# A change to a kernel

A Trainium2 kernel in raw Bass. Each change is traced through the code before it is run; then its result is given, and at the end why.

## The kernel

This version passes the check below. Parts that the changes do not touch are left out, as marked.

~~~python
from contextlib import ExitStack
import numpy as np
import concourse.bass as bass
from concourse import mybir
F32 = mybir.dt.float32
BF16 = mybir.dt.bfloat16
ALU = mybir.AluOpType
ACT = mybir.ActivationFunctionType
FREE = mybir.AxisListType.X
P = 128
D = 256
DC = D // P
L = 64
LK = 96
EPS = 1e-5
BANK = 512
HALF = P // 2
KV0, G0, HD0 = 8, 4, 8
H0 = KV0 * G0
J0 = KV0 // 2
H1, HD1 = 16, 16
H1M = H1 // 2
# ... lines 23 to 30 stand in the diff
E, HID = 8, 128
NE = E + 1
GROUPS = ((8, 1), (0, 4), (4, 4))
HF = 1024
FC = HF // P
ROUND = 12582912.0
MASK = -3.0e38
SMALL_RING, BIG_RING = 4, 2
PARTS = {
    "S1": (1, "f1_scale", 1, 1), "S2": (0, "f2_scale", 1, 1),
    "A1": (0, "qTA", 1, 1),
    "A2.0": (1, "nmA", 4, 1), "A2.1": (1, "nmA", 4, 2), "A2.2": (1, "nmA", 4, 3),
    "A2.3": (1, "nmA", 4, 4), "A3": (0, "mTA", 1, 1), "A4.0": (1, "PA", 4, 1), "A4.1": (1, "PA", 4, 2),
    "A4.2": (1, "PA", 4, 3), "A4.3": (1, "PA", 4, 4), "A5.0": (0, "OA", 2, 1), "A5.1": (0, "OA", 2, 2),
    "A6.0": (0, "oA", 2, 1), "A6.1": (0, "oA", 2, 2),
    "B1": (0, "xTB", 1, 1), "B2": (1, "vB", 3, 1), "B3": (1, "vB", 3, 2), "B4": (1, "vB", 3, 3),
    "B5.0": (0, "hTB", 3, 1), "B5.1": (0, "hTB", 3, 2), "B5.2": (0, "hTB", 3, 3), "B6": (0, "x2_done", 1, 1),
    "C1": (0, "xTC", 1, 1), "C2.0": (0, "qTC", 1, 1), "C2.1": (0, "VC", 1, 1), "C4.0": (1, "nmC", 2, 1),
    "C4.1": (1, "nmC", 2, 2), "C5": (0, "mTC", 1, 1), "C6.0": (1, "PC", 2, 1), "C6.1": (1, "PC", 2, 2),
    "C7": (0, "OC", 1, 1), "C8": (0, "oC", 1, 1), "C9": (0, "oTC", 1, 1), "C10": (0, "x3_done", 1, 1),
    "D1": (0, "yT", 1, 1), "D2": (1, "z", 1, 1), "D3": (0, "gT", 1, 1), "D4": (0, "y2", 1, 1),
# ... lines 52 to 73 stand in the diff
SETUP_SLOT = 0
SETUP_SLOTS = {"S1": (SETUP_SLOT,), "S2": (SETUP_SLOT,)}
CHAIN = {
    "dve": {"S1": 3, "S2": 3, "A0": 1, "B0": 1, "B2": 10, "B3": 1, "B4": 1, "C0": 1, "D0": 1, "DX": 5, "D2c": 3},
    "pool": {"A0": 1, "B0": 1, "C0": 1, "D0": 1, "A1": 3, "A2": 1, "C4": 1, "C2.0": 3, "C2.1": 3, "K": 3},
}
def parsed(text):
    for word in text.split():
        part, _, lag = word.partition("/")
        yield part, int(lag or 0)
PROGRAM = {engine: list(parsed(text)) for engine, text in PROGRAMS.items()}
LAST_LAG = max(lag for program in PROGRAM.values() for _, lag in program)
def active(part, n, tiles, lag):
    if part == "K":
        return n * KCHUNK < tiles
    if part in SETUP_SLOTS:
        return n in SETUP_SLOTS[part]
    return 0 <= n - lag < tiles
def ring_uses(tiles, which, size):
    at, order = {}, []
    for n in range(tiles + LAST_LAG):
        for part, lag in PROGRAM["tensor"]:
            if active(part, n, tiles, lag) and PARTS[part][0] == which:
                at[n - lag, part] = (len(order), order[-size] if len(order) >= size else None)
                order.append((n - lag, part))
    return at
# ... lines 100 to 105 stand in the diff
        def sem(name):
            return ctx.enter_context(nc.semaphore(name))
        big = [ctx.enter_context(nc.psum_tensor(f"big{i}", [P, 2 * BANK], F32)) for i in range(BIG_RING)]
        small = [ctx.enter_context(nc.psum_tensor(f"small{i}", [P, BANK], F32)) for i in range(SMALL_RING)]
        rings = (small, big)
        full = [[sem(f"{name}{i}_full") for i in range(len(ring))] for name, ring in zip(("small", "big"), rings)]
# ... lines 112 to 117 stand in the diff
        half = sb("minus_half", [P, 1])
        round_to = sb("round_to", [P, 1])
        w_ab = [sb(f"w{n}T", [P, DC, E * HID]) for n in (1, 3)]
        w_sg = sb("sw1T_gateT", [P, DC, HID + E])
        w_s3 = sb("sw3T", [P, DC, HID])
        w_2 = sb("w2T", [P, NE, D])
        w_q = sb("WqT", [P, DC, D])
        w_kv = sb("WkvT", [LK, 2 * D])
        w_o = sb("WoutT", [P, DC, D])
        f1q = sb("f1q", [P, DC, HF], BF16)
        f2q = sb("f2q", [P, FC, D], BF16)
        f1s = sb("f1_scale", [P, HF])
        f2s = sb("f2_scale", [P, D])
        def two(name, shape, dt=F32):
            return [sb(f"{name}_{u}", shape, dt) for u in range(2)]
        X = sb("x", [P, TILES, D])
        cT = two("ctxT", [LK, P])
        stats = {s: sb(f"stats{s}", [P, 6]) for s in "ABCD"}
        mv = {s: sb(f"mean_var{s}", [P, 2]) for s in "ABCD"}
        var = {s: sb(f"var{s}", [P, 1]) for s in "ABCD"}
# ... lines 138 to 147 stand in the diff
        mTA = sb("neg_maxT_A", [2 * H0, P], BF16)
        VA = two("VA", [P, KV0, SLOT])
        PA = sb("PA", [P, H0, P])
        OA = sb("OA", [P, 2, BANK])
        rlA = sb("rlA", [P, 2, H0 // 2])
        oA = sb("oA", [P, D])
        xTB = sb("xTB", [P, DC, P])
        eB = sb("gate_exp", [P, E])
        rt = {n: sb(f"route_{n}", [P, E]) for n in ("den", "score", "v", "rank", "sel", "half", "c")}
        gt = sb("gt", [P, E, E])
        eq = sb("eq", [P, E, E])
        tB = sb("tB", [P, NE * HID])
        uB = tB
        vB = sb("vB", [P, NE * HID])
        hB = vB
        hTB = sb("hTB", [P, NE, P])
# ... lines 164 to 171 stand in the diff
        nm2C = sb("neg_max2C", [P, 2, H1], BF16)
# ... lines 173 to 178 stand in the diff
        oTC = sb("oTC", [P, DC, P])
        qs1 = sb("qscale1", [P, 3])
        qs2 = two("qscale2", [P, 3])
        yq = sb("yq", [P, D], BF16)
        yT = sb("yT", [P, DC, P], BF16)
        zbuf = sb("z", [P, 2, HF])
        tbuf = sb("th", [P, 2, HF])
        g2 = sb("g2", [P, HF])
        y2 = sb("y2", [P, D])
        gq_words, gT_words = sb("gq", [P, HF // 2]), sb("gT", [P, HF // 2])
        gq = gq_words[:].bitcast(BF16)
        gT = gT_words[:].bitcast(BF16).rearrange("p (k t) -> p k t", t=P)
        ksrc, krest = gq_words[0:L, :], gT_words[0:L, :]
        z, zz, inner, th = zbuf[:, 0, :], zbuf[:, 1, :], tbuf[:, 0, :], tbuf[:, 1, :]
        f1, f1a = zbuf, tbuf
        f2, f2a = (x[:].rearrange("p c (k d) -> p (c k) d", d=D) for x in (zbuf, tbuf))
# ... lines 195 to 206 stand in the diff
        chain_sem = {(e, s): sem(f"{e}_step_{s}") for e in CHAIN for s in CHAIN[e]}
        pool_fill, dve_set = sem("pool_fill"), sem("dve_set")
        class Slot:
            def __init__(self, eng, n, part, lag):
                self.eng, self.n, self.part, self.tile = eng, n, part, n - lag
            def wait(self, name, t, per_tile=1, k=None):
                self.eng.wait_ge(S[name], t * per_tile + (per_tile if k is None else k))
            def before(self, name, t, per_tile=1):
                if t > 0:
                    self.eng.wait_ge(S[name], t * per_tile)
            def landed(self, name, t, times=1):
                self.eng.wait_ge(S[f"{name}{t % 2}"], 16 * times * (t // 2 + 1))
# ... lines 219 to 234 left out
        class Chain:
# ... lines 236 to 238 left out
            def __call__(self, slot, t, ins, wait=True):
                part = slot.part
                ins.then_inc(chain_sem[self.kind, part], 1)
# ... lines 242 to 244 left out
        def walk(eng, engine, parts):
            for n in range(slots):
                for part, lag in PROGRAM[engine]:
                    if active(part, n, TILES, lag):
                        name, _, j = part.partition(".")
                        slot = Slot(eng, n, part, lag)
                        parts[name](slot, slot.tile, slot.tile % 2, *([int(j)] if j else []))
        block = ctx.enter_context(nc.Block())
        @block.sync
        def _(sp):
            def load_x(t):
                sp.dma_start(X[:, t, :], a["x"][t]).then_inc(S[f"x_in{t % 2}"], 16)
            def load_v(t):
                sp.dma_start(VA[t % 2][:, :, 0:HD0], a["ctx"][t].rearrange("p (h d) -> p h d", d=HD0))\
                    .then_inc(S[f"v_in{t % 2}"], 16)
            def load_k(i):
                sp.dma_start(ksrc, a["ctxK"][:, i * KCHUNK * P:(i + 1) * KCHUNK * P]).then_inc(S["ksrc_in"], 16)
            def load_weights():
                sp.dma_start(bias[:], a["bias"].unsqueeze(0).broadcast_to([P, E])).then_inc(S["bias_in"], 16)
                for c in range(DC):
                    sp.dma_start(w_sg[:, c, 0:HID], a["sw1T"][c]).then_inc(w_in["B"], 16)
                    sp.dma_start(w_sg[:, c, HID:HID + E], a["gateT"][c]).then_inc(w_in["B"], 16)
                    sp.dma_start(w_s3[:, c, :], a["sw3T"][c]).then_inc(w_in["B"], 16)
                    sp.dma_start(w_ab[0][:, c, :], a["w1T"][c]).then_inc(w_in["B"], 16)
                    sp.dma_start(w_ab[1][:, c, :], a["w3T"][c]).then_inc(w_in["B"], 16)
                sp.dma_start(w_2[:, 0:E, :], a["w2T"].rearrange("e h d -> h e d")).then_inc(w_in["B"], 16)
                sp.dma_start(w_2[:, E, :], a["sw2T"]).then_inc(w_in["B"], 16)
                for c in range(DC):
                    sp.dma_start(f1[:, c, :], a["f1T"][c]).then_inc(w_in["D1"], 16)
                for c in range(DC):
                    sp.dma_start(w_q[:, c, :], a["WqT"][c]).then_inc(w_in["C"], 16)
                    sp.dma_start(w_o[:, c, :], a["WoutT"][c]).then_inc(w_in["C"], 16)
                sp.dma_start(w_kv[0:L, :], a["WkvT"]).then_inc(w_in["C"], 16)
            load_x(0)
            load_k(0)
            load_x(1)
# ... lines 281 to 307 stand in the diff
                    row = c * HALF + K0
                    sp.dma_start(QA[u][row:row + 2, :, :], mTA[c * H0:(c + 1) * H0, :]).then_inc(S["mrowsA"], 16)
            def V(s, t, u):
                if t + 2 < TILES:
                    s.wait("OA", t, 2)
                    load_v(t + 2)
            def C0(s, t, u):
                s.before("VC", t - 1)
                sp.dma_start(cT[u][0:L, :], a["ctxT"][t]).then_inc(S[f"ctxT_in{u}"], 16)
            def S2(s, t, u):
# ... lines 318 to 330 stand in the diff
                    sp.dma_start(QC[u][K1 + i:K1 + i + 1, :, :], mTC[i * H1:(i + 1) * H1, :]).then_inc(S["mrowsC"], 16)
# ... lines 332 to 338 stand in the diff
        def _(pe):
            mm, transpose = nc.tensor.matmul, nc.tensor.transpose
            def bf(ps):
                return ps[:].bitcast(BF16)
            def S1(s, t, u):
                s.eng.wait_ge(S["f1_abs"], 1)
                ps, full = s.fill()
                for b in range(2):
                    for c in range(DC):
# ... lines 348 to 350 left out
            def S2(s, t, u):
                s.eng.wait_ge(S["f2_abs"], 1)
# ... lines 353 to 355 left out
                last.then_inc(full, 1)
            def turn(s, src, idn):
                ps, full = s.fill()
                dst = ps if src.dtype == F32 else bf(ps)
                for c in range(DC):
                    last = transpose(dst[:, c * P:(c + 1) * P], src[:, c * P:(c + 1) * P], idn[:])
                last.then_inc(full, 1)
            def A1(s, t, u):
                s.wait("xnA", t)
# ... lines 365 to 372 stand in the diff
                        rows = slice(c * HALF, c * HALF + K0)
                        last = mm(ps[:, c * BANK + g * P:c * BANK + (g + 1) * P], QA[u][rows, G0 * j + g, :],
                                  KA[rows, j, t * P:(t + 1) * P], start=True, stop=True)
                last.then_inc(full, 1)
            def A3(s, t, u):
                s.wait("nm2A", t)
                ps, full = s.fill()
                transpose(bf(ps)[0:2 * H0, 0:P], nm2A[:].rearrange("p c i h -> p (c i h)"), identb[:]).then_inc(full, 1)
            def A4(s, t, u, j):
                if j == 0:
                    s.wait("mrowsA", t, 32)
                ps, full = s.fill()
                for c in range(2):
                    rows = slice(c * HALF, c * HALF + KA_ROWS)
                    last = mm(ps[:, c * BANK:(c + 1) * BANK], KA[rows, j, t * P:(t + 1) * P],
                              QA[u][rows, G0 * j:G0 * (j + 1), :], start=True, stop=True)
                last.then_inc(full, 1)
            def A5(s, t, u, r):
                if r == 0:
                    s.landed("v_in", t)
                    s.wait("PA", t, 4)
                ps, full = s.fill()
                for j in range(J0):
                    kv = 2 * j + r
                    last = mm(ps[SLOT * j:SLOT * (j + 1), :], VA[u][:, kv, :], PA[:, kv * G0:(kv + 1) * G0, :],
                              start=True, stop=True)
                last.then_inc(full, 1)
            def A6(s, t, u, r):
                s.wait("OA", t, 2, r + 1)
                ps, full = s.fill()
                for g in range(G0):
                    last = transpose(ps[:, g * P:(g + 1) * P], OA[:, r, g * P:(g + 1) * P], ident[:])
                last.then_inc(full, 1)
            def B1(s, t, u):
                s.wait("xnB", t)
# ... lines 408 to 414 left out
            def B2(s, t, u):
# ... lines 416 to 419 left out
            def B3(s, t, u):
                experts(s, *([w[:, c, 0:BANK] for c in range(DC)] for w in w_ab), BANK, BANK)
            def B4(s, t, u):
                experts(s, *([w[:, c, BANK:] for c in range(DC)] for w in w_ab), BANK, BANK)
            def B5(s, t, u, j):
# ... lines 425 to 433 left out
            def B6(s, t, u):
# ... lines 435 to 439 left out
            def C1(s, t, u):
                s.wait("xnC", t)
                turn(s, xn["C"], ident)
            def C2(s, t, u, j):
                if t == 0:
                    pe.wait_ge(w_in["C"], 16 * (2 * DC + 1))
                if j == 0:
                    s.wait("xTC", t)
                else:
                    s.landed("ctxT_in", t)
                ps, full = s.fill()
                for m in range(2):
                    chunk = slice(m * P, (m + 1) * P)
                    if j == 0:
                        for c in range(DC):
                            last = mm(ps[:, chunk], w_q[:, c, chunk], xTC[:, c, :], start=(c == 0), stop=(c == DC - 1))
                    else:
                        mm(ps[:, chunk], w_kv[:, chunk], cT[u][:], start=True, stop=True)
                if j == 1:
                    last = mm(ps[:, D:2 * D], cT[u][:], w_kv[:, D:2 * D], start=True, stop=True)
# ... lines 460 to 467 stand in the diff
                       start=True, stop=False)
                    for i in range(4):
                        h = 8 * j + 4 * b + i
                        last = mm(ps[:, b * BANK + i * P:b * BANK + (i + 1) * P], QC[u][0:K1, h, :], KC[u][0:K1, h, :],
                                  start=False, stop=(i == 3))
                last.then_inc(full, 1)
            def C5(s, t, u):
                s.wait("nm2C", t)
                ps, full = s.fill()
                transpose(bf(ps)[0:2 * H1, 0:P], nm2C[:].rearrange("p i h -> p (i h)"), identb[:]).then_inc(full, 1)
            def C6(s, t, u, j):
# ... lines 479 to 481 left out
                for i in range(8):
                    h = 8 * j + i
                    last = mm(ps[:, i * P:(i + 1) * P], KC[u][:, h, :], QC[u][:, h, :], start=True, stop=True)
                last.then_inc(full, 1)
            def C7(s, t, u):
                s.wait("PC_causal", t, 2)
                ps, full = s.fill()
                for i in range(4):
                    for j in range(4):
                        h = 4 * i + j
                        last = mm(ps[SLOT * j:SLOT * (j + 1), i * P:(i + 1) * P], VC[u][:, h, :], PC[:, h, :],
                                  start=True, stop=True)
                last.then_inc(full, 1)
            def C8(s, t, u):
# ... lines 496 to 500 left out
            def C9(s, t, u):
                s.wait("oC", t)
                turn(s, oC, ident)
            def C10(s, t, u):
# ... lines 505 to 509 left out
            def D1(s, t, u):
                s.wait("yq", t)
                turn(s, yq, identb)
            def D2(s, t, u):
                if t == 0:
                    pe.wait_ge(S["f1q"], 1)
                s.wait("yT", t)
                ps, full = s.fill()
                for b in range(2):
                    for c in range(DC):
                        last = mm(ps[:, b * BANK:(b + 1) * BANK], yT[:, c, :], f1q[:, c, b * BANK:(b + 1) * BANK],
                                  start=(c == 0), stop=(c == DC - 1))
                last.then_inc(full, 1)
            def D3(s, t, u):
                s.wait("gq", t)
                ps, full = s.fill()
                for k in range(FC):
                    last = transpose(bf(ps)[:, k * P:(k + 1) * P], gq[:, k * P:(k + 1) * P], identb[:])
                last.then_inc(full, 1)
            def D4(s, t, u):
                if t == 0:
                    pe.wait_ge(S["f2q"], 1)
                s.wait("gT", t)
                ps, full = s.fill()
                for k in range(FC):
                    last = mm(ps[:, 0:D], gT[:, k, :], f2q[:, k, :], start=(k == 0), stop=(k == FC - 1))
# ... lines 536 to 541 stand in the diff
        @block.scalar
        def _(act):
            op = nc.scalar.activation
            def S1(s, t, u):
                act.wait_ge(w_in["D1"], 16 * DC)
                op(f1a[:], f1[:], ACT.Abs).then_inc(S["f1_abs"], 1)
            def S2(s, t, u):
                act.wait_ge(w_in["D2"], 16)
                act.wait_ge(S["f1_scale"], 1)
                op(f2a, f2, ACT.Abs).then_inc(S["f2_abs"], 1)
            def A1(s, t, u):
                ps = s.read()
                s.before("qpA", t)
                op(qTA[:].rearrange("p c t -> p (c t)"), ps[:, 0:D], ACT.Copy).then_inc(S["qTA"], 1)
            def A3(s, t, u):
                ps = s.read()
                s.before("mrowsA", t, 32)
                op(mTA[:], ps[:].bitcast(BF16)[0:2 * H0, 0:P], ACT.Copy).then_inc(S["mTA"], 1)
            def C5(s, t, u):
                ps = s.read()
                s.before("mrowsC", t, 32)
                op(mTC[:], ps[:].bitcast(BF16)[0:2 * H1, 0:P], ACT.Copy).then_inc(S["mTC"], 1)
            def exps(s, j, dst, scale, name):
                ps = s.read()
                return op(dst[:, 8 * j:8 * (j + 1), :], ps[:].rearrange("p (h t) -> p h t", t=P), ACT.Exp,
                          scale=scale).then_inc(S[name], 1)
            def A4(s, t, u, j):
                if j == 0:
                    s.before("OA", t, 2)
                exps(s, j, PA, float(HD0) ** -0.5, "PA")
            def A5(s, t, u, r):
                ps = s.read()
                s.before("oA", t, 2)
                op(OA[:, r, :], ps[:], ACT.Copy).then_inc(S["OA"], 1)
            def B1(s, t, u):
# ... lines 577 to 579 left out
            def B2(s, t, u):
# ... lines 581 to 584 left out
            def silu_tanh(s, t, e0):
                ps = s.read()
                s.wait("score", t)
                for i in range(4):
                    ins = op(tB[:, (e0 + i) * HID:(e0 + i + 1) * HID], ps[:, i * HID:(i + 1) * HID], ACT.Tanh,
                             scale=rt["half"][:, e0 + i:e0 + i + 1])
                ins.then_inc(S["tB"], 1)
            def B3(s, t, u):
                silu_tanh(s, t, 0)
            def B4(s, t, u):
                silu_tanh(s, t, 4)
            def B5(s, t, u, j):
# ... lines 597 to 601 left out
            def C1(s, t, u):
                ps = s.read()
                s.before("qTC", t)
                op(xTC[:].rearrange("p c t -> p (c t)"), ps[:, 0:D], ACT.Copy).then_inc(S["xTC"], 1)
            def C2(s, t, u, j):
                ps = s.read()
                s.before(("qpC", "kpC")[j], t)
                op((qTC, kTC)[j][:].rearrange("p m t -> p (m t)"), ps[:, 0:D], ACT.Copy).then_inc(S[("qTC", "kTC")[j]], 1)
                if j == 1:
                    s.before("OC", t - 1)
# ... lines 612 to 617 stand in the diff
            def C7(s, t, u):
                ps = s.read()
                s.before("oC", t)
                op(OC[:], ps[:], ACT.Copy).then_inc(S["OC"], 1)
            def C9(s, t, u):
                ps = s.read()
                s.before("x3_done", t)
                op(oTC[:].rearrange("p c t -> p (c t)"), ps[:, 0:D], ACT.Copy).then_inc(S["oTC"], 1)
            def D2(s, t, u):
                s.wait("z", t)
                op(zz, z, ACT.Square, scale=2.0 * 0.044715 ** 0.5).then_inc(S["zz"], 1)
            def D2b(s, t, u):
                s.wait("inner", t)
                s.before("g2", t)
                op(th, inner, ACT.Tanh, scale=2.0 * (2.0 / np.pi) ** 0.5).then_inc(S["th"], 1)
            def D2c(s, t, u):
                s.wait("g2", t)
                op(g2[:], g2[:], ACT.Identity, scale=qs2[u][:, 1:2], bias=round_to[:]).then_inc(S["gr"], 1)
            def D3(s, t, u):
# ... lines 637 to 643 stand in the diff
                                 "D3": D3})
        @block.gpsimd
        def _(pool):
            g = nc.gpsimd
            fills = [0]
            def filled(ins):
                fills[0] += 1
                ins.then_inc(pool_fill, 1)
            def after_fills():
# ... lines 653 to 660 left out
            for v in VA:
                filled(g.memset(v[:, :, HD0:SLOT], 0.0))
# ... lines 663 to 666 left out
            for v in VC:
                filled(g.memset(v[:], 0.0))
            g.memset(mask[:], 0.0).then_inc(S["consts"], 1)
            filled(g.memset(before[:], 0.0))
            pool.wait_ge(S["consts"], 1)
            after_fills()
            for v in VC:
# ... lines 674 to 677 left out
            g.affine_select(out=before[:], in_=before[:], compare_op=ALU.is_ge, fill=1.0, base=0,
                            pattern=[[-1, E], [1, E]], channel_multiplier=0).then_inc(S["consts"], 1)
# ... lines 680 to 683 left out
                    chain(s, t, g.tensor_scalar(var[stage][:], mv[stage][:, 1:2], EPS, 1.0, ALU.add, ALU.mult))
                    g.tensor_tensor(rstd[stage][:], var[stage][:], half[:], ALU.pow).then_inc(S[f"rstd{stage}"], 1)
                return part
            def split(s, t, src, parts, left, name):
                chain(s, t, g.tensor_copy(parts[0], src))
                chain(s, t, g.tensor_tensor(left, src, parts[0], ALU.subtract))
                chain(s, t, g.tensor_copy(parts[1], left))
                g.tensor_tensor(parts[2], left, parts[1], ALU.subtract).then_inc(S[name], 1)
            def K(s, t, u):
# ... lines 693 to 715 stand in the diff
            def A2(s, t, u):
                s.wait("nmA", t, 4)
                s.before("mTA", t)
                two_parts(s, t, nmA[:].rearrange("p (j c g) -> p c j g", c=2, g=G0),
                          [nm2A[:, :, i, :].rearrange("p c (j g) -> p c j g", g=G0) for i in range(2)], "nm2A")
            def C4(s, t, u):
                s.wait("nmC", t, 2)
                s.before("mTC", t)
                two_parts(s, t, nmC[:], [nm2C[:, i, :] for i in range(2)], "nm2C")
            def A6(s, t, u):
                s.wait("oA", t, 2)
                g.tensor_tensor(X[:, t, :], X[:, t, :], oA[:], ALU.add).then_inc(S["x1_done"], 1)
            def B3(s, t, u):
# ... lines 729 to 731 left out
            def B4(s, t, u):
# ... lines 733 to 739 left out
            def C6(s, t, u, j):
                s.wait("PC", t, 2, j + 1)
                p = PC[:, 8 * j:8 * (j + 1), :]
                g.affine_select(out=p, in_=p, compare_op=ALU.is_ge, fill=0.0, base=0, pattern=[[0, 8], [1, P]],
                                channel_multiplier=-1).then_inc(S["PC_causal"], 1)
            def D4(s, t, u):
                s.wait("y2", t)
                g.tensor_tensor(X[:, t, :], X[:, t, :], y2[:], ALU.add).then_inc(S["x4_done"], 1)
            walk(pool, "gpsimd", {"K": K, "A0": inv_std("A"), "B0": inv_std("B"), "C0": inv_std("C"), "D0": inv_std("D"), "A1": A1,
                                  "A2": A2, "A6": A6, "B3": B3, "B4": B4, "C2": C2, "C4": C4, "C6": C6, "D4": D4})
        @block.vector
        def _(dve):
            v = nc.vector
# ... lines 753 to 763 stand in the diff
            def ternary(s, ps, scale, rec, src, dst, n, name, done):
                v.tensor_scalar(scale, ps, 1.0 / n, 1e-5, ALU.mult, ALU.max).then_inc(S[name], 1)
                dve.wait_ge(S[name], 1)
                chain(s, 0, v.reciprocal(rec, scale))
                chain(s, 0, v.tensor_tensor(src, src, rec.unsqueeze(1).broadcast_to(list(src.shape)), ALU.mult))
                chain(s, 0, v.tensor_scalar(src, src, 1.0, -1.0, ALU.min, ALU.max))
                v.tensor_scalar(dst, src, ROUND, ROUND, ALU.add, ALU.subtract).then_inc(S[done], 1)
            def S1(s, t, u):
                dve.wait_ge(S["f1_abs"], 1)
                ps = s.read()
                ternary(s, ps[:], f1s[:], wrec[:], f1[:], f1q[:], D, "f1_scale", "f1q")
                v.tensor_scalar(f1s[:], f1s[:], 0.5, None, ALU.mult)
            def S2(s, t, u):
                dve.wait_ge(S["f2_abs"], 1)
                dve.wait_ge(S["f1q"], 1)
                ps = s.read()
                ternary(s, ps[:, 0:D], f2s[:], wrec[:, 0:D], f2, f2q[:], HF, "f2_scale", "f2q")
# ... lines 781 to 784 left out
            def A0(s, t, u):
                s.landed("x_in", t)
                stats_of(s, t, "A")
            def B0(s, t, u):
                s.wait("x1_done", t)
                stats_of(s, t, "B")
            def C0(s, t, u):
                s.wait("x2_done", t)
                stats_of(s, t, "C")
            def D0(s, t, u):
# ... lines 795 to 799 left out
            def AX(s, t, u):
                s.before("qTA", t)
                normal(s, t, "A").then_inc(S["xnA"], 1)
            def BX(s, t, u):
                s.before("xTB", t)
                normal(s, t, "B").then_inc(S["xnB"], 1)
            def CX(s, t, u):
                s.before("xTC", t)
                normal(s, t, "C").then_inc(S["xnC"], 1)
# ... lines 809 to 818 left out
            def neg_max(s, j, dst, name):
                ps = s.read()
                v.tensor_reduce(dst[:, 8 * j:8 * (j + 1)], ps[:].rearrange("p (h t) -> p h t", t=P), FREE, ALU.max,
                                negate=True).then_inc(S[name], 1)
            def A2(s, t, u, j):
                if j == 0:
                    s.before("nm2A", t)
                neg_max(s, j, nmA, "nmA")
            def C4(s, t, u, j):
# ... lines 828 to 830 left out
            def A6(s, t, u, r):
                if r == 0:
                    s.before("x1_done", t)
                ps = s.read()[:].rearrange("p (g j c) -> p g j c", g=G0, c=SLOT)
                rl = rlA[:, r, :].rearrange("p (g j) -> p g j", g=G0).unsqueeze(3)
                v.reciprocal(rl, ps[:, :, :, ONE0:ONE0 + 1]).then_inc(S["rlA"], 1)
                s.wait("rlA", t, 2, r + 1)
                v.tensor_tensor(oA[:, r * P:(r + 1) * P].rearrange("p (d j g) -> p g j d", j=J0, g=G0), ps[:, :, :, 0:HD0],
                                rl.broadcast_to([P, G0, J0, HD0]), ALU.mult).then_inc(S["oA"], 1)
# ... lines 840 to 842 left out
            def B2(s, t, u):
# ... lines 844 to 846 left out
                def ch(ins):
                    chain(s, t, ins)
# ... lines 849 to 851 left out
                if t == 0:
                    dve.wait_ge(S["bias_in"], 16)
                    dve.wait_ge(S["consts"], 2)
# ... lines 855 to 876 left out
            def B3(s, t, u):
                products(s, t, 0, 2)
            def B4(s, t, u):
                products(s, t, 4, 3)
            def B6(s, t, u):
                ps = s.read()
                v.tensor_tensor(X[:, t, :], ps[:, 0:D], X[:, t, :], ALU.add).then_inc(S["x2_done"], 1)
            def C8(s, t, u):
                ps = s.read()[:].rearrange("p (h c) -> p h c", c=SLOT)
# ... lines 886 to 888 left out
                v.tensor_tensor(oC[:].rearrange("p (h d) -> p h d", d=HD1), ps[:, :, 0:HD1],
                                rlC[:].unsqueeze(2).broadcast_to([P, H1, HD1]), ALU.mult).then_inc(S["oC"], 1)
            def C10(s, t, u):
                ps = s.read()
                v.tensor_tensor(X[:, t, :], ps[:, 0:D], X[:, t, :], ALU.add).then_inc(S["x3_done"], 1)
            def D1(s, t, u):
# ... lines 895 to 897 left out
            def D2(s, t, u):
# ... lines 899 to 901 left out
            def D2b(s, t, u):
# ... lines 903 to 905 left out
            def D2c(s, t, u):
# ... lines 907 to 910 left out
            def D2d(s, t, u):
                s.wait("gr", t)
                s.before("gT", t)
                if t == 0:
                    dve.wait_ge(S["kpA"], TILES // KCHUNK)
                v.tensor_scalar(gq, g2[:], ROUND, 127.0, ALU.subtract, ALU.min).then_inc(S["gq"], 1)
            def D4(s, t, u):
                s.before("x4_done", t)
                ps = s.read()
                v.scalar_tensor_tensor(out=y2[:], in0=ps[:, 0:D], scalar=qs2[u][:, 2:3], in1=f2s[:], op0=ALU.mult,
                                       op1=ALU.mult).then_inc(S["y2"], 1)
            walk(dve, "vector", {"S1": S1, "S2": S2, "A0": A0, "B0": B0, "C0": C0, "D0": D0, "AX": AX, "BX": BX, "CX": CX, "DX": DX,
                                 "A2": A2, "A6": A6, "B2": B2, "B3": B3, "B4": B4, "B6": B6, "C4": C4, "C8": C8,
                                 "C10": C10, "D1": D1, "D2": D2, "D2b": D2b, "D2c": D2c, "D2d": D2d, "D4": D4})
# ... lines 925 to 931 stand in the diff
    get = {k: np.asarray(v) for k, v in inputs.items()}
    x = get["x"]
    tiles = x.shape[0]
    order = stream_order()
    rows = chunked(np.arange(D))
    kv_rows = np.concatenate([rows, D + np.arange(D)])
    def laid(v, *shape):
        return np.ascontiguousarray(v).reshape(shape)
    arrays = {
        "x": laid(x[:, :, order], tiles, P, D),
        "ctx": laid(get["ctx_512"], tiles, P, L),
        "ctxT": laid(get["ctx_512"].transpose(0, 2, 1), tiles, L, P),
        "ctxK": laid(get["ctx_512"].transpose(2, 0, 1).reshape(J0, 2, HD0, tiles, P).transpose(1, 2, 0, 3, 4), L, tiles * P),
        "bias": laid(get["L0_ffn_expert_bias"], E),
        "gateT": laid(get["L0_ffn_gate_w"].T[order], DC, P, E),
        "w1T": laid(get["L0_ffn_w1"].transpose(2, 0, 1)[order], DC, P, E * HID),
        "w3T": laid(get["L0_ffn_w3"].transpose(2, 0, 1)[order], DC, P, E * HID),
        "w2T": laid(get["L0_ffn_w2"].transpose(0, 2, 1)[:, :, order], E, HID, D),
        "sw1T": laid(get["L0_ffn_sw1"].T[order], DC, P, HID),
        "sw3T": laid(get["L0_ffn_sw3"].T[order], DC, P, HID),
        "sw2T": laid(get["L0_ffn_sw2"].T[:, order], HID, D),
        "WqT": laid(get["L1_xattn_Wq"].T[order][:, rows], DC, P, D),
        "WkvT": laid(get["L1_xattn_Wkv_expand"].T[:, kv_rows], L, 2 * D),
        "WoutT": laid(get["L1_xattn_Wout"].T[:, order], DC, P, D),
        "f1T": laid(get["L1_ffn_w1"].T[order], DC, P, HF),
        "f2T": laid(get["L1_ffn_w2"].T[:, order], FC, P, D),
    }
    nc = bacc.Bacc("TRN2", target_bir_lowering=False, num_devices=1)
    a = {k: nc.dram_tensor(f"in_{k}", v.shape, F32, kind="ExternalInput").ap() for k, v in arrays.items()}
    out = nc.dram_tensor("out", (tiles, P, D), F32, kind="ExternalOutput").ap()
# ... lines 962 to 964 left out
    result[:, :, order] = r.results[0]["out"]
    return result
~~~

## The check

Each version is built for the chip and then run in the instruction-level simulator with its race detector on. The run must end, and the outputs must be finite and agree with the reference within bounds. A version can fail by a data race, a semaphore race, a deadlock, NaN or inf, wrong values, a read of memory that it has not written, or a refusal by the build. The simulator fills memory that was never written with NaN and refuses most reads of bytes that still belong to an earlier tile. The race detector takes semaphore waits and drains, with what follows from them, as order. Queue order serves between TensorE's matmuls and transposes, except in the row-tile case below; on another engine it does not order a compute instruction's write after an earlier compute instruction's read, whatever the distance. It also counts as data races, when nothing orders them, two engines on one PSUM bank and 32-partition quadrant, reads included; two matmuls from different row tiles of one tiling mode into one bank and quadrant; and two Pool instructions in which different Q7 cores both read or both write the same 16 partitions, the cores being counted from each operand's start partition. A wait on an engine's compute instruction covers its earlier compute instructions. Most reads of SBUF or PSUM bytes last written under another tensor's name are refused, padding included.

## Change 1, to the kernel above

~~~diff
--- before.py
+++ after.py
@@ -23,8 +23,7 @@
 SLOT = 32
 ONE0, ONE1 = HD0, HD1
 NP = 6
-Q_PART = (0, 0, 0, 1, 1, 2)
-K_PART = (2, 0, 1, 0, 1, 0)
+STACK = ((0, 3), (3, 2), (5, 1))
 K0, K1 = NP * HD0, NP * HD1
 KA_ROWS, KM = K0 + 2, K1 + 2
 KCHUNK = 4
@@ -52,22 +51,22 @@
 }
 PROGRAMS = {
     "sync": """
-        K A1/0 A3/0 C0/0 C2.1/0 C2.0/0 C5/0 V/0 S2 D4/4
+        K A1/0 A1r/0 A3/0 C0/4 C2.1/4 C2r.1/4 C2.0/4 C2r.0/4 C5/4 V/0 S2 D4/4
         """,
     "tensor": """
         A1/0 A2.0/0 A2.1/0 A2.2/0 A2.3/0 A3/0 A4.0/0 A4.1/0 A4.2/0 A4.3/0 A5.0/0 A5.1/0 A6.0/0 A6.1/0
-        B1/0 B2/0 B3/0 B4/0 B5.0/0 B5.1/0 B5.2/0 B6/0 C2.1/0 C1/0 C2.0/0 C4.0/0 C4.1/0 C5/0 C6.0/0 C6.1/0 C7/0 C8/0 C9/0
-        C10/0 S1 S2 D1/4 D2/4 D3/4 D4/4
+        B1/0 B2/0 B3/0 B4/0 B5.0/0 B5.1/0 B5.2/0 B6/0 C2.1/4 C1/4 C2.0/4 C4.0/4 C4.1/4 C5/4 C6.0/4 C6.1/4 C7/4 C8/4 C9/4
+        C10/4 S1 S2 D1/4 D2/4 D3/4 D4/4
         """,
     "scalar": """
-        A1/0 A3/0 A4.0/0 A4.1/0 A4.2/0 A4.3/0 A5.0/0 A5.1/0 B1/0 B2/0 B3/0 B4/0 B5.0/0 B5.1/0 B5.2/0 C2.1/0 C1/0 C2.0/0 C5/0
-        C6.0/0 C6.1/0 C7/0 C9/0 S1 S2 D2/4 D2b/4 D2c/4 D3/4
+        A1/0 A3/0 A4.0/0 A4.1/0 A4.2/0 A4.3/0 A5.0/0 A5.1/0 B1/0 B2/0 B3/0 B4/0 B5.0/0 B5.1/0 B5.2/0 C2.1/4 C1/4 C2.0/4 C5/4
+        C6.0/4 C6.1/4 C7/4 C9/4 S1 S2 D2/4 D2b/4 D2c/4 D3/4
         """,
     "gpsimd": """
-        A0/0 K A1/0 A2/0 A6/0 B0/0 B3/0 B4/0 C0/0 C2.1/0 C2.0/0 C4/0 C6.0/0 C6.1/0 D0/4 D4/4
+        A0/0 K A1/0 A2/0 A6/0 B0/0 B3/0 B4/0 C0/4 C2.1/4 C2.0/4 C4/4 C6.0/4 C6.1/4 D0/4 D4/4
         """,
     "vector": """
-        A0/0 AX/0 A2.0/0 A2.1/0 A2.2/0 A2.3/0 A6.0/0 A6.1/0 B0/0 BX/0 B2/0 B3/0 B4/0 B6/0 C0/0 CX/0 C4.0/0 C4.1/0 C8/0 C10/0
+        A0/0 AX/0 A2.0/0 A2.1/0 A2.2/0 A2.3/0 A6.0/0 A6.1/0 B0/0 BX/0 B2/0 B3/0 B4/0 B6/0 C0/4 CX/4 C4.0/4 C4.1/4 C8/4 C10/4
         S1 S2 D0/4 DX/4 D1/4 D2/4 D2b/4 D2c/4 D2d/4 D4/4
         """,
 }
@@ -100,6 +99,10 @@
 def build(nc, a, out, TILES):
     slots = TILES + LAST_LAG
     uses = [ring_uses(TILES, w, size) for w, size in enumerate((SMALL_RING, BIG_RING))]
+    parts_kA = [nc.dram_tensor(f"parts_kA{i}", (3, 2, HD0, J0 * KCHUNK * P), BF16).ap() for i in range(TILES // KCHUNK)]
+    parts_qA = [nc.dram_tensor(f"parts_qA{u}", (3, HD0, H0 // 2, 2, P), BF16).ap() for u in range(2)]
+    parts_qC = [nc.dram_tensor(f"parts_qC{u}", (3, HD1, H1M * 2 * P), BF16).ap() for u in range(2)]
+    parts_kC = [nc.dram_tensor(f"parts_kC{u}", (3, HD1, H1M * 2 * P), BF16).ap() for u in range(2)]
     with ExitStack() as ctx:
         def sb(name, shape, dt=F32):
             return ctx.enter_context(nc.sbuf_tensor(name, shape, dt))
@@ -112,6 +115,7 @@
         ident = sb("ident", [P, P])
         identb = sb("identb", [P, P], BF16)
         ones = sb("ones", [P, P])
+        onesb = sb("onesb", [P, P], BF16)
         mask = sb("mask", [P, P], BF16)
         before = sb("before", [P, E, E])
         bias = sb("bias", [P, E])
@@ -138,10 +142,9 @@
         rstd = {s: sb(f"rstd{s}", [P, 1]) for s in "ABCD"}
         xn = {s: sb(f"xn{s}", [P, D]) for s in "ABCD"}
         rest = sb("rest", [P, D])
-        KP = sb("KP", [L, 3, KCHUNK * P], BF16)
         KA = sb("KA", [P, J0, TILES * P], BF16)
         qTA = sb("qTA", [P, 2, P])
-        QP = two("QP", [P, 3, 2, P], BF16)
+        QP = two("QP", [P, 3, 2 * P], BF16)
         QA = two("QA", [P, H0 // 2, P], BF16)
         nmA = sb("neg_maxA", [P, H0])
         nm2A = sb("neg_max2A", [P, 2, 2, H0 // 2], BF16)
@@ -164,8 +167,8 @@
         xTC = sb("xTC", [P, DC, P])
         qTC = sb("qTC", [P, 2, P])
         kTC = sb("kTC", [P, 2, P])
-        QPC = two("QPC", [P, 3, 2, P], BF16)
-        KPC = two("KPC", [P, 3, 2, P], BF16)
+        QPC = two("QPC", [P, 3, 2 * P], BF16)
+        KPC = two("KPC", [P, 3, 2 * P], BF16)
         KC = two("KC", [KM, H1, P], BF16)
         QC = two("QC", [KM, H1, P], BF16)
         nmC = sb("neg_maxC", [P, H1])
@@ -173,6 +176,7 @@
         mTC = sb("neg_maxT_C", [2 * H1, P], BF16)
         VC = two("VC", [P, H1, SLOT])
         PC = sb("PC", [P, H1, P])
+        KP = PC[0:L, 0:6, :].rearrange("p h t -> p (h t)").bitcast(BF16).rearrange("p (r t) -> p r t", r=3)
         OC = sb("OC", [P, BANK])
         rlC = sb("rlC", [P, H1])
         oC = sb("oC", [P, D])
@@ -195,12 +199,12 @@
         wrec = g2
         w_in = {k: sem(f"w_in_{k}") for k in ("B", "C", "D1", "D2")}
         S = {k: sem(k) for k in (
-            "consts", "idents", "stacks_set", "bias_in", "f1_abs", "f2_abs", "f1_scale", "f2_scale", "f1q", "f2q",
+            "consts", "idents", "onesb", "stacks_set", "bias_in", "f1_abs", "f2_abs", "f1_scale", "f2_scale", "f1q", "f2q",
             "x_in0", "x_in1", "v_in0", "v_in1", "ctxT_in0", "ctxT_in1", "stored0", "stored1",
-            "ksrc_in", "kpA", "varA", "varB", "varC", "varD", "rstdA", "rstdB", "rstdC", "rstdD", "xnA", "xnB", "xnC",
-            "qTA", "qpA", "QA_in0", "QA_in1", "nmA", "nm2A", "mTA", "mrowsA", "PA", "OA", "rlA", "oA", "x1_done",
+            "ksrc_in", "kpA", "kpA_out", "varA", "varB", "varC", "varD", "rstdA", "rstdB", "rstdC", "rstdD", "xnA", "xnB", "xnC",
+            "qTA", "qpA", "qpA_out0", "qpA_out1", "QA_in0", "QA_in1", "nmA", "nm2A", "mTA", "mrowsA", "PA", "OA", "rlA", "oA", "x1_done",
             "xTB", "gate_exp", "score", "route_c", "tB", "vB", "hB", "hTB", "x2_done",
-            "xTC", "qTC", "kTC", "VC", "qpC", "kpC", "QC_in0", "QC_in1", "KC_in0", "KC_in1",
+            "xTC", "qTC", "kTC", "VC", "qpC", "kpC", "qpC_out0", "qpC_out1", "kpC_out0", "kpC_out1", "QC_in0", "QC_in1", "KC_in0", "KC_in1",
             "nmC", "nm2C", "mTC", "mrowsC", "PC", "PC_causal", "OC", "rlC", "oC", "oTC", "x3_done",
             "yq", "yT", "z", "zz", "inner", "th", "g2", "gr", "gq", "gT", "y2", "x4_done")}
         KA_in = [sem(f"KA_in{i}") for i in range(TILES // KCHUNK)]
@@ -281,27 +285,37 @@
             sp.wait_ge(S["consts"], 1)
             load_v(0)
             load_v(1)
+            sp.wait_ge(S["onesb"], 1)
+            for c in range(2):
+                sp.dma_start(KA[c * HALF + K0:c * HALF + K0 + 2, :, :], onesb[:]).then_inc(S["stacks_set"], 16)
+            for x in KC:
+                sp.dma_start(x[K1:KM, :, :], onesb[0:2 * H1, :]).then_inc(S["stacks_set"], 16)
             load_weights()
-            sp.wait_ge(S["stacks_set"], 1)
             def K(s, t, u):
                 i = s.n
                 sp.wait_ge(S["kpA"], i + 1)
-                for c in range(2):
-                    for r in range(NP):
-                        row = c * HALF + r * HD0
-                        sp.dma_start(KA[row:row + HD0, :, i * KCHUNK * P:(i + 1) * KCHUNK * P],
-                                     KP[c * L // 2:(c + 1) * L // 2, K_PART[r], :]).then_inc(KA_in[i], 16)
+                sp.dma_start(parts_kA[i].rearrange("r c d (j t) -> (c d j) r t", j=J0), KP).then_inc(S["kpA_out"], 16)
                 if (i + 1) * KCHUNK < TILES:
                     load_k(i + 1)
+                sp.wait_ge(S["kpA_out"], 16 * (i + 1))
+                for c in range(2):
+                    for row, n in STACK:
+                        sp.dma_start(KA[c * HALF + row * HD0:c * HALF + (row + n) * HD0, :, i * KCHUNK * P:(i + 1) * KCHUNK * P],
+                                     parts_kA[i][3 - n:3, c]).then_inc(KA_in[i], 16)
             def A1(s, t, u):
                 s.wait("qpA", t)
+                if t >= 2:
+                    s.landed("QA_in", t - 2, 6)
+                sp.dma_start(parts_qA[u].rearrange("r d h c t -> (d h) r (c t)"), QP[u][:]).then_inc(S[f"qpA_out{u}"], 16)
+                if t + 2 < TILES:
+                    load_x(t + 2)
+            def A1r(s, t, u):
+                s.landed("qpA_out", t)
                 s.before("PA", t - 1, 4)
                 for c in range(2):
-                    for r in range(NP):
-                        row = c * HALF + r * HD0
-                        sp.dma_start(QA[u][row:row + HD0, :, :], QP[u][:, Q_PART[r], c, :]).then_inc(S[f"QA_in{u}"], 16)
-                if t + 2 < TILES:
-                    load_x(t + 2)
+                    for row, n in STACK:
+                        sp.dma_start(QA[u][c * HALF + row * HD0:c * HALF + (row + n) * HD0, :, :], parts_qA[u][0:n, :, :, c, :].rearrange("r d h t -> (r d) h t"))\
+                            .then_inc(S[f"QA_in{u}"], 16)
             def A3(s, t, u):
                 s.wait("mTA", t)
                 for c in range(2):
@@ -318,13 +332,19 @@
                 sp.wait_ge(S["f1q"], 1)
                 sp.dma_start(f2, a["f2T"].rearrange("k p d -> p k d")).then_inc(w_in["D2"], 16)
             def C2(s, t, u, j):
-                dst, src, name, parts = ((QC, QPC, "Q", Q_PART), (KC, KPC, "K", K_PART))[j]
-                s.wait(("qpC", "kpC")[j], t)
+                src, parts, name = ((QPC, parts_qC, "q"), (KPC, parts_kC, "k"))[j]
+                s.wait(f"{name}pC", t)
+                if t >= 2:
+                    s.landed(("QC_in", "KC_in")[j], t - 2, 3)
+                sp.dma_start(parts[u].rearrange("r d (h t) -> (d h) r t", h=H1M), src[u][:]).then_inc(S[f"{name}pC_out{u}"], 16)
+            def C2r(s, t, u, j):
+                s.landed(("qpC_out", "kpC_out")[j], t)
                 s.before("PC", t - 1, 2)
-                for m in range(2):
-                    for r in range(NP):
-                        sp.dma_start(dst[u][r * HD1:(r + 1) * HD1, m * H1M:(m + 1) * H1M, :], src[u][:, parts[r], m, :])\
-                            .then_inc(S[f"{name}C_in{u}"], 16)
+                for row, n in STACK:
+                    if j == 0:
+                        sp.dma_start(QC[u][row * HD1:(row + n) * HD1, :, :], parts_qC[u][0:n]).then_inc(S[f"QC_in{u}"], 16)
+                    else:
+                        sp.dma_start(KC[u][row * HD1:(row + n) * HD1, :, :], parts_kC[u][3 - n:3]).then_inc(S[f"KC_in{u}"], 16)
             def C5(s, t, u):
                 s.wait("mTC", t)
                 for i in range(2):
@@ -332,7 +352,7 @@
             def D4(s, t, u):
                 s.wait("x4_done", t)
                 sp.dma_start(out[t], X[:, t, :]).then_inc(S[f"stored{u}"], 16)
-            walk(sp, "sync", {"K": K, "S2": S2, "A1": A1, "A3": A3, "V": V, "C0": C0, "C2": C2, "C5": C5, "D4": D4})
+            walk(sp, "sync", {"K": K, "S2": S2, "A1": A1, "A1r": A1r, "A3": A3, "V": V, "C0": C0, "C2": C2, "C2r": C2r, "C5": C5, "D4": D4})
             for u in range(2):
                 sp.wait_ge(S[f"stored{u}"], 16 * (TILES // 2))
         @block.tensor
@@ -365,8 +385,8 @@
                 turn(s, xn["A"], ident)
             def A2(s, t, u, j):
                 if j == 0:
-                    s.landed("QA_in", t, 2 * NP)
-                    pe.wait_ge(KA_in[t // KCHUNK], 16 * 2 * NP)
+                    s.landed("QA_in", t, 6)
+                    pe.wait_ge(KA_in[t // KCHUNK], 16 * 6)
                 ps, full = s.fill()
                 for g in range(G0):
                     for c in range(2):
@@ -460,8 +480,8 @@
                 last.then_inc(full, 1)
             def C4(s, t, u, j):
                 if j == 0:
-                    s.landed("KC_in", t, 2 * NP)
-                    s.landed("QC_in", t, 2 * NP)
+                    s.landed("KC_in", t, 3)
+                    s.landed("QC_in", t, 3)
                 ps, full = s.fill()
                 for b in range(2):
                     mm(ps[:, b * BANK:(b + 1) * BANK], identb[:], mask[:].unsqueeze(1).broadcast_to([P, 4, P]),
@@ -536,6 +556,7 @@
                 last.then_inc(full, 1)
             pe.wait_ge(S["idents"], 1)
             pe.wait_ge(S["consts"], 2)
+            pe.wait_ge(S["stacks_set"], 16 * 4)
             walk(pe, "tensor", {"S1": S1, "S2": S2, "A1": A1, "A2": A2, "A3": A3, "A4": A4, "A5": A5, "A6": A6, "B1": B1, "B2": B2,
                                 "B3": B3, "B4": B4, "B5": B5, "B6": B6, "C1": C1, "C2": C2, "C4": C4, "C5": C5, "C6": C6,
                                 "C7": C7, "C8": C8, "C9": C9, "C10": C10, "D1": D1, "D2": D2, "D3": D3, "D4": D4})
@@ -612,6 +633,8 @@
                     op(VC[u][:, :, 0:HD1], ps[:, D:2 * D].rearrange("p (h d) -> p h d", d=HD1), ACT.Copy)\
                         .then_inc(S["VC"], 1)
             def C6(s, t, u, j):
+                if t == 0:
+                    act.wait_ge(S["kpA_out"], 16 * (TILES // KCHUNK))
                 if j == 0:
                     s.before("OC", t)
                 exps(s, j, PC, float(HD1) ** -0.5, "PC")
@@ -637,7 +660,6 @@
                 ps = s.read()
                 s.before("y2", t)
                 op(gT_words[:].bitcast(BF16), ps[:].bitcast(BF16), ACT.Copy).then_inc(S["gT"], 1)
-            act.wait_ge(S["stacks_set"], 1)
             act.wait_ge(S["consts"], 1)
             walk(act, "scalar", {"S1": S1, "S2": S2, "A1": A1, "A3": A3, "A4": A4, "A5": A5, "B1": B1, "B2": B2, "B3": B3, "B4": B4, "B5": B5,
                                  "C1": C1, "C2": C2, "C5": C5, "C6": C6, "C7": C7, "C9": C9, "D2": D2, "D2b": D2b, "D2c": D2c,
@@ -693,23 +715,22 @@
                 i = s.n
                 pool.wait_ge(S["ksrc_in"], 16 * (i + 1))
                 if i:
-                    pool.wait_ge(KA_in[i - 1], 16 * 2 * NP)
-                split(s, t, ksrc, [KP[:, r, :] for r in range(3)], krest, "kpA")
-            def split_tile(s, t, u, src, parts, name, moved):
+                    pool.wait_ge(S["kpA_out"], 16 * i)
+                split(s, t, ksrc, [KP[:, 2 - r, :] for r in range(3)], krest, "kpA")
+            def split_tile(s, t, u, src, parts, order, name):
                 if t >= 2:
-                    s.landed(moved, t - 2, 2 * NP)
-                split(s, t, src[:], [parts[u][:, r, :, :] for r in range(3)],
-                      rest[:].rearrange("p (c t) -> p c t", c=2), name)
+                    s.landed(f"{name}_out", t - 2)
+                split(s, t, src[:].rearrange("p c t -> p (c t)"), [parts[u][:, r, :] for r in order], rest[:], name)
             def A1(s, t, u):
                 s.wait("qTA", t)
-                split_tile(s, t, u, qTA, QP, "qpA", "QA_in")
+                split_tile(s, t, u, qTA, QP, (0, 1, 2), "qpA")
             def C2(s, t, u, j):
                 if j == 0:
                     s.wait("qTC", t)
-                    split_tile(s, t, u, qTC, QPC, "qpC", "QC_in")
+                    split_tile(s, t, u, qTC, QPC, (0, 1, 2), "qpC")
                 else:
                     s.wait("kTC", t)
-                    split_tile(s, t, u, kTC, KPC, "kpC", "KC_in")
+                    split_tile(s, t, u, kTC, KPC, (2, 1, 0), "kpC")
             def two_parts(s, t, x, parts, name):
                 chain(s, t, g.tensor_copy(parts[0], x))
                 g.tensor_tensor(parts[1], x, parts[0], ALU.subtract).then_inc(S[name], 1)
@@ -753,11 +774,7 @@
             chain = Chain(dve, "dve")
             for x in (w_kv, *cT):
                 v.memset(x[L:LK, :], 0.0)
-            for c in range(2):
-                v.memset(KA[c * HALF + SLOT:(c + 1) * HALF, :, :], 1.0)
-            for x in KC:
-                ins = v.memset(x[K1:KM, :, :], 1.0)
-            ins.then_inc(S["stacks_set"], 1)
+            v.memset(onesb[:], 1.0).then_inc(S["onesb"], 1)
             v.memset(ones[:], 1.0)
             dve.wait_ge(pool_fill, 4)
             v.tensor_copy(identb[:], ident[:]).then_inc(S["idents"], 1)
@@ -925,7 +942,7 @@
 def stream_order(heads=H0, d=HD0):
     return np.arange(D).reshape(J0, 2, G0, HD0).transpose(1, 3, 0, 2).reshape(-1)
 def chunked(heads_axis):
-    return heads_axis.reshape(2, H1M, HD1).transpose(0, 2, 1).reshape(-1)
+    return heads_axis.reshape(H1M, 2, HD1).transpose(1, 2, 0).reshape(-1)
 def kernel(**inputs):
     import concourse.bacc as bacc
     from concourse.bass_utils import run_bass_kernel_spmd
~~~

### Trace

1. The hunks, in order.
- `Q_PART`/`K_PART` become `STACK = ((0, 3), (3, 2), (5, 1))`.
- Program texts: stage C moves from lag 0 to lag 4 on all five engines, and sync gains `A1r`, `C2r.1`, `C2r.0`.
- Four families of bf16 DRAM scratch: `parts_kA{i}`, `parts_qA{u}`, `parts_qC{u}`, `parts_kC{u}`.
- `onesb` is added. `KP` becomes a view of `PC[0:64, 0:6]`. `QP`, `QPC`, `KPC` are flattened to [P, 3, 256].
- New semaphores: `onesb`, `kpA_out`, `qpA_out0/1`, `qpC_out0/1`, `kpC_out0/1`.
- Sync: four ones DMAs counted on `stacks_set`. K, A1 and C2 store to DRAM, then the stacks are read back.
- PE: counts become 6 and 3, plus a wait for `stacks_set` 64.
- ACT: C6 gains a `kpA_out` wait, and the `stacks_set` wait goes.
- Pool: waits move to the `_out` semaphores, and K parts are written in reverse order.
- Vector: stack memsets are replaced by one memset of `onesb`.
- Host: `chunked` is reordered.

2. Does the stack still form the same products? The old pairs (Q,K) are (0,2),(0,0),(0,1),(1,0),(1,1),(2,0). Q now takes `parts_qA[0:n]`: 0,1,2 | 0,1 | 0. K is stored with part r at index 2-r, and `[3 - n:3]` gives 2,1,0 | 1,0 | 0. The pairs are (0,2),(1,1),(2,0),(0,1),(1,0),(0,0). These are the same six, and only the summation order changes.

3. Q layout for A. `stream_order` gives (c, d, j, g), so a chunk's partition is d*16 + h. The store maps `"r d h c t -> (d h) r (c t)"`: d stride 4096, h stride 256, which merge into 128 partitions, and (c t) is 256 wide. The source `QP[u][:]` is [128, 3, 256]. The reload for n=3 takes [24, 16, 128], with r stride 32768 = 8*4096, so (r d) merges. The destination `QA[u][c*64+0:c*64+24]` is [24, 16, 128]. Row ranges per half are 0:24, 24:40, 40:48, and together they fill K0 = 48.

4. K layout for A. `ctxK` partitions are (c, d, j), 64 of them. The store view `(c d j) r t` has strides 16384, 2048, 512, which merge. The reload `parts_kA[i][0:3, c]` is (3, 8, 2048), and the destination is [24, 4, 512]. Both have 49152 elements in the order r, d, j, t. Does the differing shape matter? The replaced lines paired [8, 4, 512] with a [32, 512] source, so unequal shapes of equal count were already accepted. The destination steps partitions only in dim 0 as written, as the Trainium skill's DMA page asks of an SBUF side. The non-mergeable r/d split is on the DRAM side. This leaves a small risk in how the builder pairs the patterns, but no fault is printed.

5. C layout. The new `chunked` is reshape(8, 2, 16).transpose(1, 2, 0): chunk m, partition d*8+a, head 2a+m. The store `"r d (h t) -> (d h) r t"` with h=8 gives t=256 = (m, token). DRAM row d is then (a, m, token), and the head position is 2a+m. The reload into `QC[u][row * HD1:(row + n) * HD1, :, :]` places head 2a+m at index 2a+m. V columns stay natural (`D + np.arange(D)`), and C7 pairs `VC[u][:, h, :]` with `PC[:, h, :]`. Q and K agree with V. If the host permutation had stayed old, this would fail. It was changed in the same diff.

6. The ones rows. `onesb[:]` holds 16384 elements, and `KA[48:50, :, :]` holds 2*4*TILES*128 = 1024*TILES. Equality needs TILES = 16. The value comes from the inputs, which are not shown; KCHUNK 4 divides 16. For KC, 2*16*128 = 4096 = 32*128 from `onesb[0:2 * H1, :]`. That one closes exactly. The KA count rests on TILES, and nothing printed contradicts 16.
Writers: DVE memsets `onesb` and increments it, SP waits `S["onesb"], 1`, and four DMAs give 64. PE waits 16*4 = 64 before its walk. A4 reads rows 0:50 and 64:114, and C6 reads all 98 rows of KC. Rows 50:64 are not read. Covered.

7. DRAM hazards. Read after write: SP waits `s.landed("qpA_out", t)`, 16*(t//2+1). For t=0 that is 16, for t=7 it is 64, for t=15 it is 128. One store per tile per parity makes the full count exact. The skill's DMA page says queue order does not order two DMAs and the completion semaphore does, and that wait is present. For K it is `kpA_out >= 16*(i+1)`.
Write after read: the store for t=2 waits `QA_in0 >= 96`, which is six DMAs of tile 0. At t=15, `QA_in1 >= 96*7`, and only tiles 1,3,..,13 have incremented it. For C it is 48 per tile, three DMAs, matching PE's `landed("KC_in", t, 3)`. `parts_kA[i]` is written once each.

8. SBUF WAR on the parts. Pool rewrites `QP[u]` for t after `landed("qpA_out", t - 2)`. SP cannot issue store t until `qpA` reaches t+1, so no later increment can satisfy the pool wait early. The stacks: A1r waits `PA >= 4*(t-1)`, so tile t-2's A4 has been read. A3's row write follows on SP after the same wait. C2r waits `PC >= 2*(t-1)`, which covers C4 and C6 of tile t-2.

9. `KP` on `PC`. Bytes: 6*128*4 = 3072 per partition = 3*512*2. Can ACT's first exp overwrite a part still being stored? C6 for t=0 runs in slot 4 and waits `kpA_out >= 16*4 = 64` when TILES is 16. Pool K(3) and SP K(3) lie in slot 3. The last store has read KP, and Pool's writes precede that store through `kpA`. Both C6.0 and C6.1 wait. The tensor name is still `PC`, so the name rule is met, and exps rewrite all 128 partitions before any C7 read. With stage C at lag 0 the wait would hang in slot 0; at lag 4 it does not.
Pool K(i) waits `kpA_out >= 16*i` before rewriting KP. `ksrc` is reloaded after `kpA`, unchanged.

10. Does the lag shift make a cycle? In slot 4, SP runs A1, A1r and A3 of tile 4, then C0, C2.1, C2r.1, C2.0, C2r.0, C5 of tile 0, then V(4), D4(0). PE A5(4) needs `v_in` from V(2), slot 2. Pool C2.1(0) follows B4(4) and needs `kTC` from ACT, which needs PE C2.1, after B6(4) on PE. None of these needs a later SP item: ctxT comes from C0, ahead of them. D0/4 follows C10/4 on DVE. Pool D0 follows C6.1, which C7..C10 need. The order is acyclic. In slot 0, SP reaches S2 after V(0), which needs only `OA` 1 and 2, before ACT S1.
`ring_uses` derives ring positions from the same program text, so fills and reads stay consistent. In the last slot, 19, C and D of tile 15 run.

11. The removed ACT wait on `stacks_set`. The DVE memsets before it were w_kv, cT, KA and KC. ACT reads or writes none of them. `round_to` is set in lines left out; the `consts` wait remains, but which engine fills it is not printed. PE still covers w_kv and cT by `idents`, which follows them on DVE.

12. Space and semaphores: SBUF loses 3072 bytes and gains 256. Eight semaphores are added, roughly 130 in all, against the 256 on the core, of which some are reserved. Scratch DMAs keep bf16 on both sides, so HWDGE is not asked to cast. Besides ACT's wait, the removed SBUF memsets take SP's wait for `stacks_set` 1 with them, and SP waits for `onesb` instead.

13. Weighing. No certain fault appears. The riskiest new access is the `KP` view inside `PC`, closed by `act.wait_ge(S["kpA_out"], 16 * (TILES // KCHUNK))`. Next is the DRAM round trip, closed by `s.landed("qpA_out", t)` and its siblings. Remaining doubt: TILES = 16 for the ones DMA, and the uneven K reload shapes. The forecast is that the version passes.

Verdict before the run: it passes the check (chance of passing: 82 in 100).

### Result

The version passed the check.

## Why change 1 passed

A near version was refused by the build:

~~~text
AssertionError: ran out of SBUF while allocating tensor gT (dt.float32[128, 512]); need 2048B, have 1824B (base=227520, top=229344)
  line 977, in kernel: build(nc, a, out, tiles)
  line 192, in build: gq_words, gT_words = sb("gq", [P, HF // 2]), sb("gT", [P, HF // 2])
  line 108, in sb: return ctx.enter_context(nc.sbuf_tensor(name, shape, dt))
~~~

From that version to this one (the hunks that bear on the fault; 6 others are left out):

~~~diff
--- before.py
+++ after.py
@@ -52,20 +52,20 @@
 PROGRAMS = {
     "sync": """
-        K A1/0 A1r/0 A3/0 C0/0 C2.1/0 C2r.1/0 C2.0/0 C2r.0/0 C5/0 V/0 S2 D4/4
+        K A1/0 A1r/0 A3/0 C0/4 C2.1/4 C2r.1/4 C2.0/4 C2r.0/4 C5/4 V/0 S2 D4/4
         """,
     "tensor": """
         A1/0 A2.0/0 A2.1/0 A2.2/0 A2.3/0 A3/0 A4.0/0 A4.1/0 A4.2/0 A4.3/0 A5.0/0 A5.1/0 A6.0/0 A6.1/0
-        B1/0 B2/0 B3/0 B4/0 B5.0/0 B5.1/0 B5.2/0 B6/0 C2.1/0 C1/0 C2.0/0 C4.0/0 C4.1/0 C5/0 C6.0/0 C6.1/0 C7/0 C8/0 C9/0
-        C10/0 S1 S2 D1/4 D2/4 D3/4 D4/4
+        B1/0 B2/0 B3/0 B4/0 B5.0/0 B5.1/0 B5.2/0 B6/0 C2.1/4 C1/4 C2.0/4 C4.0/4 C4.1/4 C5/4 C6.0/4 C6.1/4 C7/4 C8/4 C9/4
+        C10/4 S1 S2 D1/4 D2/4 D3/4 D4/4
         """,
     "scalar": """
-        A1/0 A3/0 A4.0/0 A4.1/0 A4.2/0 A4.3/0 A5.0/0 A5.1/0 B1/0 B2/0 B3/0 B4/0 B5.0/0 B5.1/0 B5.2/0 C2.1/0 C1/0 C2.0/0 C5/0
-        C6.0/0 C6.1/0 C7/0 C9/0 S1 S2 D2/4 D2b/4 D2c/4 D3/4
+        A1/0 A3/0 A4.0/0 A4.1/0 A4.2/0 A4.3/0 A5.0/0 A5.1/0 B1/0 B2/0 B3/0 B4/0 B5.0/0 B5.1/0 B5.2/0 C2.1/4 C1/4 C2.0/4 C5/4
+        C6.0/4 C6.1/4 C7/4 C9/4 S1 S2 D2/4 D2b/4 D2c/4 D3/4
         """,
     "gpsimd": """
-        A0/0 K A1/0 A2/0 A6/0 B0/0 B3/0 B4/0 C0/0 C2.1/0 C2.0/0 C4/0 C6.0/0 C6.1/0 D0/4 D4/4
+        A0/0 K A1/0 A2/0 A6/0 B0/0 B3/0 B4/0 C0/4 C2.1/4 C2.0/4 C4/4 C6.0/4 C6.1/4 D0/4 D4/4
         """,
     "vector": """
-        A0/0 AX/0 A2.0/0 A2.1/0 A2.2/0 A2.3/0 A6.0/0 A6.1/0 B0/0 BX/0 B2/0 B3/0 B4/0 B6/0 C0/0 CX/0 C4.0/0 C4.1/0 C8/0 C10/0
+        A0/0 AX/0 A2.0/0 A2.1/0 A2.2/0 A2.3/0 A6.0/0 A6.1/0 B0/0 BX/0 B2/0 B3/0 B4/0 B6/0 C0/4 CX/4 C4.0/4 C4.1/4 C8/4 C10/4
         S1 S2 D0/4 DX/4 D1/4 D2/4 D2b/4 D2c/4 D2d/4 D4/4
         """,
@@ -143,5 +143,4 @@
         xn = {s: sb(f"xn{s}", [P, D]) for s in "ABCD"}
         rest = sb("rest", [P, D])
-        KP = sb("KP", [L, 3, KCHUNK * P], BF16)
         KA = sb("KA", [P, J0, TILES * P], BF16)
         qTA = sb("qTA", [P, 2, P])
@@ -178,4 +177,5 @@
         VC = two("VC", [P, H1, SLOT])
         PC = sb("PC", [P, H1, P])
+        KP = PC[0:L, 0:6, :].rearrange("p h t -> p (h t)").bitcast(BF16).rearrange("p (r t) -> p r t", r=3)
         OC = sb("OC", [P, BANK])
         rlC = sb("rlC", [P, H1])
@@ -634,4 +634,6 @@
                         .then_inc(S["VC"], 1)
             def C6(s, t, u, j):
+                if t == 0:
+                    act.wait_ge(S["kpA_out"], 16 * (TILES // KCHUNK))
                 if j == 0:
                     s.before("OC", t)
~~~

The tightest point is SBUF space. In the near version `KP` was its own tensor, `sb("KP", [L, 3, KCHUNK * P], BF16)`, costing 3 * 512 * 2 = 3072 bytes per partition. `onesb` adds 128 * 2 = 256. The message gives 1824 bytes free where `gT` needs 2048, a shortfall of 224. By the same arithmetic, the kernel before the change, with `KP` but without `onesb`, had 32 bytes to spare at `gT`.

This version makes `KP` a view of `PC[0:L, 0:6, :]`. That frees 3072 bytes, so `gT` fits with 2848 left. The limit comes from the message.

The view creates a hazard: ACT's exps write `PC` while chunks of `KP` may still be in use. The line that closes it is `act.wait_ge(S["kpA_out"], 16 * (TILES // KCHUNK))` in `C6` for t == 0. The last store has then landed, and `kpA` puts Pool's writes before it.

That wait needs K of chunk 3, which runs in slot 3. Stage C at lag 0 would block ACT in slot 0, and Pool behind it on `PC`, before chunk 1 is split. Lag 4 puts the first `C6` in slot 4. A version with the view but without the wait or the lag was not run.

On a chip. No chip run of this version is shown, and a pass in the simulator leaves that open.

The trace in hindsight. The forecast was right. Step 9 decided it: it sized the view at 3072 bytes, found the `kpA_out` wait and tied it to lag 4. Step 12 had the space figures, minus 3072 and plus 256, but did not say how close the limit was. The message supplies that: 32 bytes spare before the change.



Step 6 rested on TILES = 16, which is not printed, and step 4 left open the uneven shapes of the K reload. The pass settles both for the build and simulator. Step 11 noted that the fill of `round_to` is left out, and the pass found no fault there.

To carry over. When a buffer becomes a view of a later stage's buffer to save SBUF, add up the bytes against the limit. Then check that the later stage's first write waits for the last read of the view, and that the schedule lets that read happen first.
